# A change to a kernel

A Trainium2 kernel in Tile for eight cores. Each change is traced through the code before it is run; then its result is given, and at the end why.

## The inputs

From the reference program:

~~~python
kernel_name = 'mk_seq_postln_d2_jaxref_r4_bee1ac'
~~~

The reference program's inputs, by name, type and shape, before any split over the cores:

~~~text
L0_attn_x: bfloat16 [4, 1024, 512]
L0_attn_wq: bfloat16 [512, 512]
L0_attn_wk: bfloat16 [512, 512]
L0_attn_wv: bfloat16 [512, 512]
L0_attn_wo: bfloat16 [512, 512]
L0_attn_bo: bfloat16 [512]
L0_ffn_W1: bfloat16 [2048, 512]
L0_ffn_b1: bfloat16 [2048]
L0_ffn_W2: bfloat16 [512, 2048]
L0_ffn_b2: bfloat16 [512]
L1_attn_Wq: bfloat16 [512, 512]
L1_attn_bq: bfloat16 [512]
L1_attn_Wk: bfloat16 [512, 512]
L1_attn_bk: bfloat16 [512]
L1_attn_Wv: bfloat16 [512, 512]
L1_attn_bv: bfloat16 [512]
L1_attn_Wo: bfloat16 [512, 512]
L1_attn_bo: bfloat16 [512]
L1_ffn_W0: bfloat16 [2048, 512]
L1_ffn_bias0: bfloat16 [2048]
L1_ffn_W1: bfloat16 [512, 2048]
L1_ffn_bias1: bfloat16 [512]
~~~

## The kernel

This version passes the check below.

~~~python
import math
import numpy as np
from concourse import mybir, bass, bass_isa
from concourse.libnrt import get_dma_mask_from_physical, PhysicalAddress, logical_to_physical_core_id
F32 = mybir.dt.float32
BF = mybir.dt.bfloat16
FP16 = mybir.dt.float16
ALU = mybir.AluOpType
AF = mybir.ActivationFunctionType
AX = mybir.AxisListType
GROUPS = [list(range(8))]
ALL8 = ("core_a", "core_b", "hbm")
def input_shard_spec():
    return {
        "L0_attn_x": (("core_a", "core_b"), None, None),
        "L0_attn_wq": (None, "hbm"),
        "L0_attn_wk": (None, "hbm"),
        "L0_attn_wv": (None, "hbm"),
        "L0_ffn_W1": (ALL8, None),
        "L0_ffn_W2": (None, ALL8),
        "L1_attn_Wq": (ALL8, None),
        "L1_attn_Wk": (ALL8, None),
        "L1_attn_Wv": (ALL8, None),
        "L1_attn_Wo": (ALL8, None),
        "L1_ffn_W0": (ALL8, None),
        "L1_ffn_W1": (None, ALL8),
    }
class Peers:
    def __init__(self, tc):
        self.tc = tc
    def arms(self):
        return self.tc.SwitchCoreId([mybir.EngineType.Pool], n=128)
    @staticmethod
    def target(arm, rank):
        d = logical_to_physical_core_id(
            arm.logical - arm.logical % 8 + rank, arm.node_id_4, trn_type="TRN2")
        mask = get_dma_mask_from_physical(int(arm) % 128, d)
        return PhysicalAddress.from_phys(d), mask
    @staticmethod
    def incoming(arm, ranks):
        n = 0
        base = arm.logical - arm.logical % 8
        for r in ranks:
            s = logical_to_physical_core_id(base + r, arm.node_id_4, trn_type="TRN2")
            d = logical_to_physical_core_id(arm.logical, arm.node_id_4, trn_type="TRN2")
            n += bin(get_dma_mask_from_physical(s, d)).count("1")
        return n
def kernel(tc, ins, outs):
    nc = tc.nc
    out = outs[0]
    pid = nc.partition_id()
    half = pid % 2
    PE, ACT, DVE, POOL, SP = nc.tensor, nc.scalar, nc.vector, nc.gpsimd, nc.sync
    SCALE = 1.0 / math.sqrt(32.0)
    MAGIC = 12582912.0
    peers = Peers(tc)
    decay = np.exp(-np.arange(1024, dtype=np.float64) / 1024.0)
    dk = decay.reshape(2, 2, 2, 128).transpose(1, 3, 0, 2).reshape(2, 128, 4)
    dec_dram = nc.inline_tensor(
        np.ascontiguousarray(np.concatenate([dk, 1e-6 / dk], axis=2).astype(np.float32)), name="decay_tab")
    eye = np.eye(128, dtype=np.float32)
    bf = mybir.dt.np(BF)
    eyeb_dram = nc.inline_tensor(eye.astype(bf), name="eyeb_tab")
    cm = np.where(np.arange(128)[:, None] <= np.arange(128)[None, :], 3.0e38, 0.0)
    cm_dram = nc.inline_tensor(cm.astype(bf), name="cmask_tab")
    bm = np.zeros((128, 132), dtype=np.float32)
    for j in range(4):
        bm[j * 32:(j + 1) * 32, j * 32:(j + 1) * 32] = 1.0
        bm[j * 32:(j + 1) * 32, 128 + j] = 1.0
    f32_dram = nc.inline_tensor(np.ascontiguousarray(np.concatenate([eye, bm, bm], axis=1)), name="f32_tab")
    with tc.sbuf_pool(name="const", bufs=1) as cst, \
         tc.sbuf_pool(name="wts", bufs=1) as wp, \
         tc.manual_schedule(engines={mybir.EngineType.PE, mybir.EngineType.Activation, mybir.EngineType.DVE}):
        at_cm = tc.sbuf_pool(name="attn", bufs=1)
        at = at_cm.__enter__()
        pool = {}
        ps_cm = tc.psum_pool(name="ps1", bufs=1)
        pool["p"] = ps_cm.__enter__()
        bufs = {"s": 3, "a": 1, "m": 1}
        def psS(shape, dt, name):
            return pool["p"].tile(shape, dt, tag="s", bufs=bufs["s"], name=name)
        def psA(shape, dt, name):
            return pool["p"].tile(shape, dt, tag="a", bufs=bufs["a"], name=name)
        def psM(shape, dt, name):
            return pool["p"].tile(shape, dt, tag="m", bufs=bufs["m"], name=name)
        xin = at.tile([128, 8, 512], BF, name="xin")
        xd = ins["L0_attn_x"]
        def load_x(eng, t0, n):
            eng.dma_start(out=xin[:, t0:t0 + n, :],
                          in_=xd[0, t0 * 128:(t0 + n) * 128, :].rearrange("(t p) d -> p t d", p=128))
        wq = at.tile([128, 4, 256], BF, name="wq")
        wk = at.tile([128, 4, 256], BF, name="wk")
        wv = at.tile([128, 4, 256], BF, name="wv")
        w1n = at.tile([128, 2, 512], BF, name="w1n")
        w2n = at.tile([128, 4, 256], BF, name="w2n")
        qkn = wp.tile([128, 512], BF, name="qkn")
        von = wp.tile([128, 512], BF, name="von")
        f0n = wp.tile([128, 2, 512], BF, name="f0n")
        f1n = wp.tile([128, 4, 256], BF, name="f1n")
        identb = cst.tile([128, 128], BF, name="identb")
        cmask = cst.tile([128, 128], BF, name="cmask")
        f32t = cst.tile([128, 392], F32, name="f32t")
        identf = f32t[:, 0:128]
        bmask = f32t[:, 128:392].rearrange("p (a b) -> p a b", a=2)
        def load_c(eng, tl, nm):
            eng.dma_start(out=tl[:], in_=ins[nm][:, :].rearrange("(c p) d -> p c d", p=128))
        load_x(SP, 0, 2)
        ACT.dma_start(out=identb[:], in_=eyeb_dram[:, :])
        load_c(ACT, wk, "L0_attn_wk")
        load_c(SP, wq, "L0_attn_wq")
        load_c(ACT, w1n, "L0_ffn_W1")
        load_x(SP, 2, 2)
        load_c(ACT, w2n, "L0_ffn_W2")
        load_c(SP, wv, "L0_attn_wv")
        SP.dma_start(out=cmask[:], in_=cm_dram[:, :])
        SP.dma_start(out=f32t[:], in_=f32_dram[:, :])
        load_x(SP, 4, 2)
        load_x(SP, 6, 2)
        SP.dma_start(out=qkn[0:64, :], in_=ins["L1_attn_Wq"][:, :])
        SP.dma_start(out=qkn[64:128, :], in_=ins["L1_attn_Wk"][:, :])
        SP.dma_start(out=von[0:64, :], in_=ins["L1_attn_Wv"][:, :])
        SP.dma_start(out=von[64:128, :], in_=ins["L1_attn_Wo"][:, :])
        load_c(SP, f0n, "L1_ffn_W0")
        load_c(SP, f1n, "L1_ffn_W1")
        bst = cst.tile([36, 128], BF, name="bstage")
        SP.dma_start(out=bst[0:16, :], in_=ins["L0_ffn_b1"][:].rearrange("(c p) -> c p", p=128))
        SP.dma_start(out=bst[16:32, :], in_=ins["L1_ffn_bias0"][:].rearrange("(c p) -> c p", p=128))
        SP.dma_start(out=bst[32:36, :], in_=ins["L1_attn_bq"][:].rearrange("(c p) -> c p", p=128))
        wo = wp.tile([128, 4, 512], BF, name="wo")
        wod = ins["L0_attn_wo"]
        SP.dma_start(out=wo[:, 0:2, :], in_=wod[bass.ds(half * 256, 256), :].rearrange("(c p) d -> p c d", p=128))
        SP.dma_start(out=wo[:, 2:4, :], in_=wod[bass.ds(256 - half * 256, 256), :].rearrange("(c p) d -> p c d", p=128))
        xown = wp.tile([128, 4, 512], BF, name="xown")
        for q in range(2):
            SP.dma_start(out=xown[:, 2 * q:2 * q + 2, :],
                         in_=xd[0, bass.ds(half * 256 + q * 512, 256), :].rearrange("(t p) d -> p t d", p=128))
        brow = cst.tile([1, 5, 512], BF, name="brow")
        for i, nm in enumerate(("L0_attn_bo", "L1_attn_bk", "L1_attn_bv", "L1_attn_bo", "L1_ffn_bias1")):
            SP.dma_start(out=brow[:, i, :], in_=ins[nm][None, :])
        b2bc = cst.tile([128, 512], BF, name="b2bc")
        SP.dma_start(out=b2bc[:], in_=ins["L0_ffn_b2"][:].partition_broadcast(128))
        dtab = cst.tile([128, 8], F32, name="dtab")
        SP.dma_start(out=dtab[:], in_=dec_dram[bass.ds(half, 1), :, :].rearrange("o p c -> (o p) c"))
        ACT.preload_act_table_set("natural_log_exp_and_others")
        ones = cst.tile([128, 512], BF, name="ones")
        DVE.memset(ones[:], 1.0)
        zeros = cst.tile([1, 32], BF, name="zeros")
        DVE.memset(zeros[:], 0.0)
        onesf = cst.tile([128, 128], F32, name="onesf")
        DVE.memset(onesf[:], 1.0)
        epsc = cst.tile([128, 3], F32, name="epsc")
        DVE.memset(epsc[:, 0:1], 1e-5)
        DVE.memset(epsc[:, 1:2], MAGIC)
        DVE.memset(epsc[:, 2:3], -0.5)
        def warm(n):
            pw = psS([128, 512], F32, "warm")
            for _ in range(n):
                PE.matmul(pw[:], lhsT=ones[:, 0:128], rhs=ones[:], start=True, stop=True)
        warm(7)
        xT = at.tile([128, 4, 1024], BF, name="xT")
        KQ = at.tile([128, 2, 2, 1024], BF, name="KQ")
        V = at.tile([128, 8, 256], BF, name="V")
        def make_xT(ch, eng):
            pt = psM([128, 4, 2, 128], BF, "xtp")
            for t in range(2):
                for c in range(4):
                    PE.transpose(pt[:, c, t, :], xin[:, 2 * ch + t, c * 128:(c + 1) * 128], identb[:])
            eng(xT[:, :, ch * 256:(ch + 1) * 256], pt[:].rearrange("p c t w -> p c (t w)"))
        part = {}
        def proj_KQ(g, ch, k, eng=None, psX=psM):
            if k == 0:
                part["kq"] = psX([128, 2, 256], F32, "projT")
            ps = part["kq"]
            for c in range(4):
                PE.matmul(ps[:, k, :], lhsT=(wk, wq)[k][:, c, g * 128:(g + 1) * 128],
                          rhs=xT[:, c, ch * 256:(ch + 1) * 256], start=(c == 0), stop=(c == 3))
            if k:
                (eng or DVE.tensor_copy)(KQ[:, g, :, ch * 256:(ch + 1) * 256], ps[:])
        def proj_V(ch, t, eng=None):
            if t == 0:
                part["v"] = psM([128, 2, 256], F32, "projV")
            ps = part["v"]
            for c in range(4):
                PE.matmul(ps[:, t, :], lhsT=xT[:, c, (2 * ch + t) * 128:(2 * ch + t + 1) * 128],
                          rhs=wv[:, c, :], start=(c == 0), stop=(c == 3))
            if t:
                (eng or DVE.tensor_copy)(V[:, 2 * ch:2 * ch + 2, :], ps[:])
        def gather(dst, src, stream):
            with tc.collective(replica_groups=GROUPS, stream=stream, shared_outs=[dst[:]], sems=1) as cc:
                inc = cc.remote_dma_broadcast_einops(dst[:], src[:], remote_sem=cc.sems[0], repeat="R p f -> S p R f")
                cc.wait_inc(cc.sems[0], inc, acquire=[dst[:]])
        am = cst.tile([128, 2], F32, name="am")
        amg = cst.tile([128, 8, 2], F32, name="amg")
        dl = cst.tile([128, 2], F32, name="dl")
        dl2 = cst.tile([128, 2], F32, name="dl2")
        dlb = cst.tile([128, 4], F32, name="dlb")
        sh1 = wp.tile([128, 2048], BF, name="sh1")
        sh2 = wp.tile([128, 1024], BF, name="sh2")
        WF = wp.tile([128, 8, 2048], BF, name="WF")
        WA = wp.tile([128, 8, 1024], BF, name="WA")
        T = [at.tile([128, 1024], BF, name="T%d" % i) for i in range(2)]
        wflat = [w1n[:].rearrange("p a b -> p (a b)"), w2n[:].rearrange("p a b -> p (a b)")]
        cp = cst.tile([128, 4], F32, name="cp")
        cnts = cst.tile([1, 4], F32, name="cnts")
        cng = cst.tile([1, 8, 4], F32, name="cng")
        al = cst.tile([1, 4], F32, name="al")
        aln = cst.tile([1, 2, 2], F32, name="aln")
        alb = cst.tile([128, 4], F32, name="alb")
        bcolf = cst.tile([128, 36], F32, name="bcolf")
        def absmax(i):
            DVE.tensor_reduce(am[:, i:i + 1], wflat[i], axis=AX.X, op=ALU.max, apply_absolute_value=True)
        scr = cst.tile([128, 4], F32, name="scr")
        POOL.memset(scr[:], 1.0)
        def pool_pow(after):
            POOL.tensor_scalar(scr[0:1, 0:1], after, 0.0, 1.0, op0=ALU.mult, op1=ALU.add)
            POOL.tensor_tensor(scr[0:1, 1:2], scr[0:1, 0:1], epsc[0:1, 2:3], op=ALU.pow)
        def pool_reduce(after):
            POOL.tensor_scalar(scr[:, 2:3], after, 0.0, None, op0=ALU.mult)
            POOL.partition_all_reduce(scr[:, 3:4], scr[:, 2:3], 128, bass_isa.ReduceOp.max)
        def absmax_send():
            gather(amg, am, "amax")
        def thresholds():
            DVE.tensor_reduce(dl[:], amg[:].rearrange("p r k -> p k r"), axis=AX.X, op=ALU.max)
            POOL.partition_all_reduce(dl2[:], dl[:], 128, bass_isa.ReduceOp.max)
            pool_pow(dl2[0:1, 0:1])
            DVE.tensor_scalar(dlb[:, 0:2], dl2[:], 0.05, None, op0=ALU.mult)
            DVE.tensor_scalar(dlb[:, 2:4], dl2[:], -0.05, None, op0=ALU.mult)
        def ternarize(i):
            A = at.tile([128, 1024], BF, name="mA", tag="mA")
            B = at.tile([128, 1024], BF, name="mB", tag="mB")
            DVE.tensor_scalar(A[:], wflat[i], dlb[:, i:i + 1], None, op0=ALU.is_gt)
            DVE.tensor_scalar(B[:], wflat[i], dlb[:, 2 + i:3 + i], None, op0=ALU.is_lt)
            DVE.tensor_tensor(T[i][:], A[:], B[:], op=ALU.subtract)
        def trans_block(dst_aps, src_aps, eng=None):
            pt = psM([128, len(src_aps), 128], BF, "wtp")
            for j, s in enumerate(src_aps):
                PE.transpose(pt[:, j, :], s, identb[:])
            (eng or DVE.tensor_copy)(dst_aps, pt[:])
        def wf1():
            trans_block(sh1[:, 0:1024].rearrange("p (c k) -> p c k", c=8),
                        [T[0][:, h * 512 + c * 128:h * 512 + (c + 1) * 128] for c in range(4) for h in range(2)])
        def wf2():
            trans_block(sh1[:, 1024:2048].rearrange("p (h k) -> p h k", h=8),
                        [T[1][:, o * 256 + h * 128:o * 256 + (h + 1) * 128] for h in range(2) for o in range(4)])
            gather(WF, sh1, "wf")
        s2 = sh2[:].rearrange("p (c m) -> p c m", c=4)
        def wa1():
            trans_block(s2[:, :, 0:128], [qkn[:, c * 128:(c + 1) * 128] for c in range(4)])
        def wa2():
            trans_block(s2[:, :, 128:256], [von[:, c * 128:(c + 1) * 128] for c in range(4)])
            gather(WA, sh2, "wa")
        def wg():
            trans_block(sh3[:, 0:1024].rearrange("p (c k) -> p c k", c=8),
                        [f0n[:, h, c * 128:(c + 1) * 128] for c in range(4) for h in range(2)], ACT.copy)
            trans_block(sh3[:, 1024:2048].rearrange("p (c k) -> p c k", c=8),
                        [f1n[:, o, h * 128:(h + 1) * 128] for h in range(2) for o in range(4)], ACT.copy)
            gather(WG, sh3, "wg")
        def count(i):
            pq = psM([128, 2, 128], F32, "pq")
            for k, src in ((0, wflat[i]), (1, T[i][:])):
                for j in range(8):
                    PE.matmul(pq[:, k, :], lhsT=T[i][:, j * 128:(j + 1) * 128], rhs=src[:, j * 128:(j + 1) * 128],
                              start=(j == 0), stop=(j == 7))
            P = at.tile([128, 2, 128], F32, name="mP")
            DVE.tensor_tensor(P[:], pq[:], identf[:, None, :].to_broadcast([128, 2, 128]), op=ALU.mult)
            DVE.tensor_reduce(cp[:, 2 * i:2 * i + 2], P[:], axis=AX.X, op=ALU.add)
        def count_send():
            pc = psM([1, 4], F32, "pcnt")
            PE.matmul(pc[:], lhsT=onesf[:, 0:1], rhs=cp[:], start=True, stop=True)
            DVE.tensor_copy(cnts[:], pc[:])
            gather(cng, cnts, "cnt")
        def alphas():
            DVE.tensor_reduce(al[:], cng[:].rearrange("p r k -> p k r"), axis=AX.X, op=ALU.add)
            alv = al[:].rearrange("p (i k) -> p i k", k=2)
            DVE.tensor_scalar(aln[:, :, 1:2], alv[:, :, 1:2], 1.0, None, op0=ALU.max)
            DVE.reciprocal(aln[:, :, 1:2], aln[:, :, 1:2])
            DVE.tensor_tensor(aln[:, :, 0:1], alv[:, :, 0:1], aln[:, :, 1:2], op=ALU.mult)
        def alphas_b():
            pal = psM([128, 4], F32, "pal")
            PE.matmul(pal[:], lhsT=onesf[0:1, :], rhs=aln[:].rearrange("p i k -> p (i k)"), start=True, stop=True)
            DVE.tensor_copy(alb[:], pal[:])
        def bias_cols():
            pbc = psM([128, 36], BF, "pbc")
            PE.transpose(pbc[:], bst[:], identb[0:36, 0:36])
            DVE.tensor_copy(bcolf[:], pbc[:])
        x1 = wp.tile([128, 4, 512], FP16, name="x1")
        x1T = wp.tile([128, 4, 512], FP16, name="x1T")
        lnp = wp
        lnst = {}
        def ln_bn(src, k):
            st6 = lnp.tile([128, 6], F32, name="bst6", bufs=4)
            DVE.bn_stats(st6[:], src)
            mv = lnp.tile([128, 2], F32, name="bmv", bufs=4)
            DVE.bn_aggr(mv[:], st6[:])
            lnst[k] = [mv, lnp.tile([128, 1], F32, name="brs", bufs=4)]
        def ln_rs(k, how):
            mv, rs = lnst[k]
            if how == "lnexp":
                ACT.activation(rs[:], mv[:, 1:2], AF.Ln, bias=epsc[:, 0:1])
                ACT.activation(rs[:], rs[:], AF.Exp, scale=-0.5)
            elif how == "rsqrt":
                ACT.activation(rs[:], mv[:, 1:2], AF.Abs_reciprocal_sqrt, bias=epsc[:, 0:1])
            else:
                POOL.tensor_scalar(rs[:], mv[:, 1:2], 1e-5, None, op0=ALU.add)
                POOL.tensor_tensor(rs[:], rs[:], epsc[:, 2:3], op=ALU.pow)
        def ln_ap(dst, src, k):
            mv, rs = lnst[k]
            DVE.tensor_scalar(dst, src, mv[:, 0:1], rs[:], op0=ALU.subtract, op1=ALU.mult)
        def ln_all(dst, src, k, how):
            ln_bn(src, k)
            ln_rs(k, how)
            ln_ap(dst, src, k)
        def transp(dst, src, ident, dt, t, eng):
            pt = psM([128, 4, 128], dt, "trp")
            for c in range(4):
                PE.transpose(pt[:, c, :], src[:, c * 128:(c + 1) * 128], ident[:])
            eng(dst[:, :, t * 128:(t + 1) * 128], pt[:])
        identh = cst.tile([128, 128], FP16, name="identh")
        ctx = at.tile([128, 4, 2, 256], BF, name="ctx")
        cx = wp.tile([128, 2, 4, 256], BF, name="cx")
        def exchange_ctx(qh):
            with tc.collective(replica_groups=GROUPS, stream="ctx%d" % qh, shared_outs=[cx[:, qh, 2:4, :]], sems=1) as cc:
                for arm in peers.arms():
                    me = arm.logical % 8
                    pa, mask = peers.target(arm, me ^ 1)
                    cc.remote_dma(cx[:, qh, 2:4, :], ctx[:, 2 * qh + 1 - me % 2, :, :], remote_sem=cc.sems[0],
                                  pid=pa.pnc, routing_id=pa.rid, dma_engine_mask=mask)
                    cc.wait_inc(cc.sems[0], peers.incoming(arm, [me ^ 1]), acquire=[cx[:, qh, 2:4, :]])
            DVE.tensor_copy(cx[:, qh, 0:2, :].rearrange("p g w -> p (g w)"),
                            ctx[:, bass.ds(half + 2 * qh, 1), :, :].rearrange("p o g w -> p (o g w)"))
        wops = {}
        def wo_mm(t, parts=(0, 1)):
            q, w = t // 2, t % 2
            if 0 in parts:
                ps = wops[t] = psM([128, 512], F32, "wops")
                PE.matmul(ps[:], lhsT=ones[0:1, 0:128], rhs=brow[:, 0, :], start=True, stop=False)
                PE.matmul(ps[:], lhsT=identb[:], rhs=xown[:, t, :], start=False, stop=False)
            ps = wops[t]
            for c in [2 * z + y for z in parts for y in range(2)]:
                PE.matmul(ps[:], lhsT=cx[:, q, c, w * 128:(w + 1) * 128], rhs=wo[:, c, :], start=False, stop=(c == 3))
        steps = [(g, qc, kp) for qc in range(4) for g in range(2) for kp in range(qc + 1)]
        Pt = {}
        def scores(i):
            g, qc, kp = steps[i]
            diag = kp == qc
            wid = 384 if diag else 512
            sts = [psS([128, 2, 512], F32, "st") for hp in range(2)]
            for k in range(2):
                off = 128 if diag and k else 0
                for h in range(4):
                    r = h * 32
                    PE.matmul(sts[h // 2][:, h % 2, k * 256:k * 256 + 256 - off],
                              lhsT=KQ[r:r + 32, g, 0, (2 * kp + k) * 128:(2 * kp + k + 1) * 128],
                              rhs=KQ[r:r + 32, g, 1, qc * 256 + off:(qc + 1) * 256],
                              start=True, stop=True, tile_position=(r, 0))
            for hp in range(2):
                P = Pt[i, hp] = at.tile([128, 2, 512], BF, name="P", bufs=6)
                ACT.activation(P[:, :, 0:wid], sts[hp][:, :, 0:wid], AF.Exp, scale=SCALE)
        def causal(i):
            g, qc, kp = steps[i]
            if kp == qc:
                for hp in range(2):
                    Pv = Pt[i, hp][:].rearrange("p h (k w) -> p h k w", k=2)[:, :, :, 0:128]
                    DVE.tensor_tensor(Pv, Pv, cmask[:, None, None, :].to_broadcast([128, 2, 2, 128]), op=ALU.min)
        rng = at.tile([128, 8], F32, name="rng")
        rng1 = at.tile([128, 2], F32, name="rng1")
        unsafe = at.tile([1, 2], mybir.dt.int32, name="unsafe")
        def check_range(qh):
            DVE.tensor_reduce(rng1[:, qh:qh + 1], rng[:, 4 * qh:4 * qh + 4], axis=AX.X, op=ALU.max)
            pr = psM([1, 128], F32, "prng")
            PE.transpose(pr[:], rng1[:, qh:qh + 1], identf)
            rm = at.tile([1, 1], F32, name="rmax", bufs=2)
            DVE.tensor_reduce(rm[:], pr[:], axis=AX.X, op=ALU.max)
            DVE.tensor_scalar(unsafe[:, qh:qh + 1], rm[:], 40.0, None, op0=ALU.is_gt)
        def shifted_softmax(qh):
            flag = nc.values_load(unsafe[0:1, qh:qh + 1], min_val=0, max_val=1)
            with tc.If(flag != 0):
                pl = psM([128, 128], BF, "plow")
                PE.transpose(pl[:], cmask[:], identb[:])
                lim = at.tile([128, 896], BF, name="lim", tag="lim")
                DVE.memset(lim[:, 0:384], 1.5e38)
                DVE.memset(lim[:, 512:896], -1.5e38)
                DVE.tensor_scalar(lim[:, 384:512], pl[:], -1.5e38, None, op0=ALU.add)
                Qz = at.tile([128, 4, 128], BF, name="fbQ")
                DVE.memset(Qz[:], 0.0)
                with tc.For_i(0, 8, 1) as i:
                    shifted_block(qh, i // 2, i % 2, lim, Qz)
        KQf = KQ[:].rearrange("p g k w -> p (g k w)")
        ctxf = ctx[:].rearrange("p c g w -> p (c g w)")
        def shifted_block(qh, t, g, lim, Qz):
            nk = 4 * (qh + 1)
            Ks = at.tile([128, 1024], BF, name="fbK")
            Vs = at.tile([128, 8, 128], BF, name="fbV")
            DVE.tensor_copy(Ks[:, 0:nk * 128], KQf[:, bass.ds(g * 2048, nk * 128)])
            DVE.tensor_copy(Vs[:, 0:nk, :], V[:, 0:nk, bass.ds(g * 128, 128)])
            for h in range(4):
                DVE.tensor_copy(Qz[h * 32:h * 32 + 32, h, :],
                                KQf[h * 32:h * 32 + 32, bass.ds(g * 2048 + t * 128 + (1024 + qh * 512), 128)])
            po = psM([128, 128], F32, "sqo")
            for h in range(4):
                r = h * 32
                sq = psS([128, 2, 512], F32, "sq")
                for j in range(qh + 1):
                    PE.matmul(sq[:, j, :], lhsT=Qz[:, h, :], rhs=Ks[:, j * 512:(j + 1) * 512], start=True, stop=True)
                flat = sq[:].rearrange("p a b -> p (a b)")[:, 0:nk * 128]
                DVE.tensor_tensor(sq[:, qh, :], sq[:, qh, :], lim[:, bass.ds(384 - t * 128, 512)], op=ALU.min)
                mx = at.tile([128, 4], F32, name="fbm", bufs=2)
                DVE.tensor_reduce(mx[:, 0:1], flat, axis=AX.X, op=ALU.max)
                DVE.tensor_scalar(mx[:, 1:2], mx[:, 0:1], -SCALE, None, op0=ALU.mult)
                Pq = at.tile([128, 1024], BF, name="fbP", tag="mA")
                ACT.activation(Pq[:, 0:nk * 128], flat, AF.Exp, bias=mx[:, 1:2], scale=SCALE)
                DVE.tensor_reduce(mx[:, 2:3], Pq[:, 0:nk * 128], axis=AX.X, op=ALU.add)
                DVE.reciprocal(mx[:, 3:4], mx[:, 2:3])
                DVE.tensor_scalar(Pq[:, 0:nk * 128], Pq[:, 0:nk * 128], mx[:, 3:4], None, op0=ALU.mult)
                pt = psS([128, 8, 128], BF, "sqT")
                for j in range(nk):
                    PE.transpose(pt[:, j, :], Pq[:, j * 128:(j + 1) * 128], identb[:])
                PT = at.tile([128, 8, 128], BF, name="fbT", tag="mB")
                DVE.tensor_copy(PT[:, 0:nk, :], pt[:, 0:nk, :])
                for j in range(nk):
                    PE.matmul(po[r:r + 32, :], lhsT=Vs[:, j, r:r + 32], rhs=PT[:, j, :],
                              start=(j == 0), stop=(j == nk - 1), tile_position=(0, r))
            DVE.tensor_copy(ctxf[:, bass.ds((t // 2) * 512 + (t % 2) * 128 + g * 256 + qh * 1024, 128)], po[:])
        cur = {}
        def values(i):
            g, qc, kp = steps[i]
            diag = kp == qc
            if kp == 0:
                cur["acc"] = psA([128, 2, 256], F32, "acc")
                for h in range(4):
                    PE.matmul(cur["acc"][h * 32:(h + 1) * 32].rearrange("p a b -> p (a b)"), lhsT=zeros[0:1, :],
                              rhs=ones[0:1, :], start=True, stop=False, tile_position=(0, h * 32))
            acc = cur["acc"]
            for w in range(2):
                for k in range(2):
                    off = 128 if diag and k else 0
                    for h in range(4):
                        PE.matmul(acc[h * 32:(h + 1) * 32, w, off:256],
                                  lhsT=ones[:, 0:32] if w else V[:, 2 * kp + k, g * 128 + h * 32:g * 128 + (h + 1) * 32],
                                  rhs=Pt[i, h // 2][:, h % 2, k * 256:k * 256 + 256 - off],
                                  start=False, stop=(diag and k == 1 and w == 1), tile_position=(0, h * 32))
            if diag:
                src = at.tile([128, 2, 256], F32, name="accS", bufs=2)
                DVE.tensor_copy(src[:], acc[:])
                rec = at.tile([128, 256], F32, name="rec", bufs=2)
                lns = at.tile([128, 256], F32, name="lns", bufs=2)
                def rec_():
                    ACT.activation(lns[:], src[:, 1, :], AF.Ln)
                    ACT.activation(rec[:], lns[:], AF.Exp, scale=-1.0)
                def ctx_():
                    DVE.tensor_reduce(rng[:, 2 * qc + g:2 * qc + g + 1], lns[:], axis=AX.X, op=ALU.max,
                                      apply_absolute_value=True)
                    DVE.tensor_tensor(ctx[:, qc, g, :], src[:, 0, :], rec[:], op=ALU.mult)
                late.append((rec_, ctx_))
        dcopy, acopy = DVE.tensor_copy, ACT.copy
        def wo_out(t):
            z = at.tile([128, 512], F32, name="zS", bufs=2)
            DVE.tensor_copy(z[:], wops[t][:])
            wops[t] = z
            ln_bn(z[:], t)
        def ln_apw(t):
            ln_ap(x1[:, t, :], wops[t][:], t)
        late = []
        def U(f, *a, **k):
            return lambda: f(*a, **k)
        def kq(g, ch, eng=None, psX=psM):
            proj_KQ(g, ch, 0, eng, psX)
            proj_KQ(g, ch, 1, eng, psX)
        def vv(ch, eng=None):
            proj_V(ch, 0, eng)
            proj_V(ch, 1, eng)
        fill = {
            0: [U(vv, 0), U(kq, 1, 1), U(absmax, 0)],
            1: [U(vv, 1), U(absmax, 1)],
            2: [U(absmax_send), U(make_xT, 2, dcopy)],
            3: [U(kq, 0, 2)],
            4: [U(kq, 1, 2)],
            5: [U(vv, 2)],
            6: [U(thresholds), U(make_xT, 3, dcopy), U(ternarize, 0)],
            7: [U(bias_cols), U(kq, 0, 3), U(ternarize, 1)],
            8: [U(check_range, 0), U(shifted_softmax, 0), U(exchange_ctx, 0), U(wf1)],
            9: [U(wf2)],
            10: [U(kq, 1, 3)],
            11: [U(vv, 3)],
            12: [U(count, 0)],
            13: [U(count, 1)],
            14: [U(count_send), U(wo_mm, 0), U(wo_out, 0)],
            15: [U(wo_mm, 1), U(ln_rs, 0, "lnexp"), U(wo_out, 1), U(dcopy, identh[:], identb[:]), U(ln_apw, 0)],
            16: [U(ln_rs, 1, "lnexp"), U(ln_apw, 1), U(transp, x1T, x1[:, 0, :], identh, FP16, 0, dcopy)],
            17: [U(transp, x1T, x1[:, 1, :], identh, FP16, 1, dcopy)],
            18: [],
            19: [U(alphas)],
            20: [U(alphas_b)],
        }
        make_xT(0, dcopy)
        kq(0, 0, acopy, psS)
        kq(1, 0, dcopy, psS)
        scores(0)
        make_xT(1, dcopy)
        kq(0, 1, dcopy)
        n = len(steps)
        later = []
        for i in range(n + 1):
            if i + 1 < n:
                scores(i + 1)
            if i < n:
                causal(i)
            todo, late[:] = list(late), []
            for r_, _ in todo:
                r_()
            if i:
                values(i - 1)
            for c_ in later:
                c_()
            later = [c_ for _, c_ in todo]
            for f in fill.get(i, ()):
                f()
        for c_ in later:
            c_()
        for r_, c_ in late:
            r_()
            c_()
        check_range(1)
        shifted_softmax(1)
        exchange_ctx(1)
        at_cm.__exit__(None, None, None)
        ps_cm.__exit__(None, None, None)
        ps_cm = tc.psum_pool(name="ps2", bufs=1, reuse_waits="tile")
        pool["p"] = ps_cm.__enter__()
        bufs.update({"s": 2, "a": 2, "m": 2})
        lt_cm = tc.sbuf_pool(name="late", bufs=1, reuse_waits="tile")
        wk_ = lt_cm.__enter__()
        def xr(name, dt):
            return wk_.tile([128, 4, 512], dt, name=name)
        def xt(name, dt):
            return wk_.tile([128, 4, 512], dt, name=name, tag="xt", bufs=2)
        WF1 = WF[:, :, 0:1024].rearrange("p r (c h) -> p r c h", c=4)
        WF2 = WF[:, :, 1024:2048].rearrange("p r (h o) -> p r h o", h=2)
        hT = wk_.tile([128, 16, 512], FP16, name="hT")
        sh3 = wk_.tile([128, 2048], BF, name="sh3")
        WG = wk_.tile([128, 8, 2048], BF, name="WG")
        def ffn1(xTt, W1v, bias0, scale, hf, r2):
            ps = psS([128, 4, 256], F32, "f1ps")
            for k in range(4):
                for c in range(4):
                    PE.matmul(ps[:, k, :], lhsT=W1v[:, r2 * 2 + k // 2, c, (k % 2) * 128:(k % 2 + 1) * 128],
                              rhs=xTt[:, c, hf * 256:(hf + 1) * 256], start=(c == 0), stop=(c == 3))
            for k in range(4):
                i = r2 * 4 + k
                ACT.activation(hT[:, i, hf * 256:(hf + 1) * 256], ps[:, k, :], AF.Gelu,
                               bias=bcolf[:, bias0 + i:bias0 + i + 1], scale=scale)
        ACT.preload_act_table(AF.Gelu)
        a1 = alb[:, 0:1]
        ffn1(x1T, WF1, 0, a1, 0, 0)
        wa1()
        ffn1(x1T, WF1, 0, a1, 0, 1)
        wa2()
        wo_mm(2)
        wo_mm(3)
        ln_all(x1[:, 2, :], wops[2][:], 2, "pool")
        ffn1(x1T, WF1, 0, a1, 0, 2)
        ln_all(x1[:, 3, :], wops[3][:], 3, "pool")
        transp(x1T, x1[:, 2, :], identh, FP16, 2, dcopy)
        ffn1(x1T, WF1, 0, a1, 0, 3)
        transp(x1T, x1[:, 3, :], identh, FP16, 3, dcopy)
        pool_reduce(lnst[3][1][:])
        for r2 in range(4):
            ffn1(x1T, WF1, 0, a1, 1, r2)
        ACT.preload_act_table(AF.Abs_reciprocal_sqrt)
        y = wk_.tile([128, 4, 512], F32, name="y")
        ym = cst.tile([128, 4], F32, name="ym")
        for t in range(4):
            ps = psA([128, 512], F32, "f2ps")
            for i in range(16):
                PE.matmul(ps[:], lhsT=hT[:, i, t * 128:(t + 1) * 128], rhs=WF2[:, i // 2, i % 2, :],
                          start=(i == 0), stop=(i == 15))
            DVE.scalar_tensor_tensor(y[:, t, :], ps[:], alb[:, 2:3], b2bc[:], op0=ALU.mult, op1=ALU.add)
            DVE.tensor_reduce(ym[:, t:t + 1], y[:, t, :], axis=AX.X, op=ALU.max, apply_absolute_value=True)
        yg = cst.tile([128, 8, 4], F32, name="yg")
        gather(yg, ym, "ymax")
        yl = cst.tile([128, 1], F32, name="yl")
        DVE.tensor_reduce(yl[:], yg[:], axis=AX.XY, op=ALU.max)
        ysb = cst.tile([128, 4], F32, name="ysb")
        POOL.partition_all_reduce(ysb[:, 3:4], yl[:], 128, bass_isa.ReduceOp.max)
        ps_cm.__exit__(None, None, None)
        ps_cm = tc.psum_pool(name="ps3", bufs=1, reuse_waits="tile")
        pool["p"] = ps_cm.__enter__()
        def psK(shape, dt, name):
            return pool["p"].tile(shape, dt, tag="k", bufs=3, name=name)
        def psT(shape, dt, name):
            return pool["p"].tile(shape, dt, tag="t", bufs=2, name=name)
        def psZ(shape, dt, name):
            return pool["p"].tile(shape, dt, tag="z", bufs=3, name=name)
        def warmK(n):
            pw = psK([128, 512], F32, "warmK")
            for _ in range(n):
                PE.matmul(pw[:], lhsT=ones[:, 0:128], rhs=ones[:], start=True, stop=True)
        warmK(1)
        psM_ = psM
        psM = psT
        wg()
        zps = {}
        def z_x1(t):
            zps[t] = psZ([128, 512], F32, "zps")
            PE.matmul(zps[t][:], lhsT=identh[:], rhs=x1[:, t, :], start=True, stop=False)
        z_x1(0)
        z_x1(1)
        z_x1(2)
        warmK(8)
        DVE.tensor_scalar(ysb[:, 0:1], ysb[:, 3:4], 1.0 / 7.0, 1e-8, op0=ALU.mult, op1=ALU.add)
        DVE.reciprocal(ysb[:, 1:2], ysb[:, 0:1])
        pool_pow(ysb[0:1, 3:4])
        dhi = cst.tile([128, 128], BF, name="dhi")
        hib = cst.tile([128, 1], BF, name="hib")
        dlo = cst.tile([128, 128], BF, name="dlo")
        def diag_scale():
            DVE.tensor_scalar(dhi[:], identf, ysb[:, 0:1], None, op0=ALU.mult)
            DVE.tensor_copy(hib[:], ysb[:, 0:1])
            DVE.tensor_tensor(ysb[:, 2:3], ysb[:, 0:1], hib[:], op=ALU.subtract)
            DVE.tensor_scalar(dlo[:], identf, ysb[:, 2:3], None, op0=ALU.mult)
        x2, x2T = xr("x2", BF), xt("x2T", BF)
        WAv = WA[:].rearrange("p r (c m) -> p r c m", c=4)
        Kr = wk_.tile([128, 4, 512], BF, name="Kr")
        Vr = wk_.tile([128, 4, 4, 132], BF, name="Vr")
        POOL.memset(Vr[:, :, :, 128:132], 1.0)
        qts = {}
        def q_act(t):
            yt = y[:, t, :]
            ACT.activation(yt, yt, AF.Identity, bias=epsc[:, 1:2], scale=ysb[:, 1:2])
        def q_dve(t):
            qt = qts[t] = wk_.tile([128, 512], BF, name="qt", bufs=4)
            DVE.tensor_scalar(qt[:], y[:, t, :], MAGIC, 7.0, op0=ALU.subtract, op1=ALU.min)
            DVE.tensor_scalar(qt[:], qt[:], -7.0, None, op0=ALU.max)
        def z_q(t):
            PE.matmul(zps[t][:], lhsT=dhi[:], rhs=qts[t][:], start=False, stop=False)
            PE.matmul(zps[t][:], lhsT=dlo[:], rhs=qts[t][:], start=False, stop=True)
        kvps = {}
        def kv(t, k):
            ps = kvps[t, k] = psK([128, 512], F32, "kvps")
            b0, m0 = ((1, 64), (2, 128))[k]
            PE.matmul(ps[:], lhsT=ones[0:1, 0:128], rhs=brow[:, b0, :], start=True, stop=False)
            for c in range(4):
                PE.matmul(ps[:], lhsT=x2T[:, c, t * 128:(t + 1) * 128],
                          rhs=WAv[:, :, c, m0:m0 + 64], start=False, stop=(c == 3))
        def k_out(t):
            ACT.activation(Kr[:, t, :], kvps[t, 0][:], AF.Relu, scale=dtab[:, t:t + 1])
        def v_out(t):
            DVE.tensor_copy(Vr[:, t, :, 0:128], kvps[t, 1][:].rearrange("p (m k) -> p m k", m=4))
        def x2_T(t):
            transp(x2T, x2[:, t, :], identb, BF, t, acopy)
        def bn(t):
            ln_bn(zps[t][:], t)
            ln_rs(t, "rsqrt")
        def ap(t):
            ln_ap(x2[:, t, :], zps[t][:], t)
        q_act(0)
        q_act(1)
        q_act(2)
        diag_scale()
        q_dve(0)
        z_q(0)
        q_dve(1)
        z_q(1)
        bn(0)
        q_act(3)
        q_dve(2)
        ap(0)
        z_q(2)
        warmK(1)
        bn(1)
        x2_T(0)
        z_x1(3)
        warmK(2)
        q_dve(3)
        ap(1)
        kv(0, 0)
        bn(2)
        x2_T(1)
        z_q(3)
        k_out(0)
        ap(2)
        kv(0, 1)
        kv(1, 0)
        bn(3)
        x2_T(2)
        k_out(1)
        v_out(0)
        ap(3)
        kv(1, 1)
        kv(2, 0)
        x2_T(3)
        k_out(2)
        v_out(1)
        kv(2, 1)
        v_out(2)
        kv(3, 0)
        k_out(3)
        kv(3, 1)
        v_out(3)
        QTl = wk_.tile([128, 4, 512], BF, name="QTl")
        def q_proj(m):
            ps = psK([128, 512], F32, "qps")
            for c in range(4):
                for k in range(2):
                    PE.matmul(ps[k * 64:(k + 1) * 64, :], lhsT=WAv[:, 2 * m + k, c, 0:64], rhs=x2T[:, c, :],
                              start=(c == 0), stop=(c == 3), tile_position=(0, k * 64))
            ACT.activation(QTl[:, m, :], ps[:], AF.Relu, bias=bcolf[:, 32 + m:33 + m])
        q_proj(0)
        kvp = wk_.tile([128, 4, 132], F32, name="kvp")
        for mp in range(2):
            pk = psZ([128, 2, 132], F32, "pk")
            for mm in range(2):
                m = mp * 2 + mm
                for t in range(4):
                    PE.matmul(pk[:, mm, :], lhsT=Kr[:, t, m * 128:(m + 1) * 128], rhs=Vr[:, t, m, :],
                              start=(t == 0), stop=(t == 3))
            DVE.tensor_tensor(kvp[:, mp * 2:mp * 2 + 2, :], pk[:], bmask, op=ALU.mult)
        kvr = wk_.tile([128, 4, 132], F32, name="kvr")
        with tc.collective(replica_groups=GROUPS, stream="kv", shared_outs=[kvr[:]], sems=1) as cc:
            for arm in peers.arms():
                me = arm.logical % 8
                pa, mask = peers.target(arm, me ^ 1)
                cc.remote_dma(kvr[:], kvp[:], remote_sem=cc.sems[0],
                              pid=pa.pnc, routing_id=pa.rid, dma_engine_mask=mask)
                cc.wait_inc(cc.sems[0], peers.incoming(arm, [me ^ 1]), acquire=[kvr[:]])
        for m in range(1, 4):
            q_proj(m)
        warmK(2)
        kvb = wk_.tile([128, 4, 132], BF, name="kvb")
        DVE.tensor_tensor(kvb[:], kvp[:], kvr[:], op=ALU.add)
        aoT = xt("aoT", BF)
        x3, x3T = xr("x3", FP16), xt("x3T", FP16)
        pd = psT([128, 4, 16], F32, "dps")
        for t in range(4):
            for m in range(4):
                PE.matmul(pd[:, t, m * 4:(m + 1) * 4], lhsT=QTl[:, m, t * 128:(t + 1) * 128],
                          rhs=kvb[:, m, 128:132], start=True, stop=True)
        npss = []
        for t in range(4):
            ps = (psZ if t == 3 else psK)([128, 512], F32, "nps")
            npss.append(ps)
            for m in range(4):
                PE.matmul(ps[:, m * 128:(m + 1) * 128], lhsT=QTl[:, m, t * 128:(t + 1) * 128],
                          rhs=kvb[:, m, 0:128], start=True, stop=True)
        rd = wk_.tile([128, 4, 16, 1], F32, name="rd")
        DVE.tensor_tensor(rd[:, :, :, 0], pd[:], dtab[:, 4:8, None].to_broadcast([128, 4, 16]), op=ALU.add)
        DVE.reciprocal(rd[:, :, :, 0], rd[:, :, :, 0])
        aos = []
        for t in range(4):
            ao = wk_.tile([128, 16, 32], BF, name="ao", bufs=4)
            DVE.tensor_tensor(ao[:], npss[t][:].rearrange("p (h k) -> p h k", k=32),
                              rd[:, t].to_broadcast([128, 16, 32]), op=ALU.mult)
            aos.append(ao)
        pos = {}
        def ao_T(t):
            transp(aoT, aos[t][:].rearrange("p h k -> p (h k)"), identb, BF, t, acopy)
        def lwo_a(t):
            po = pos[t] = psZ([128, 512], F32, "lwo")
            PE.matmul(po[:], lhsT=ones[0:1, 0:128], rhs=brow[:, 3, :], start=True, stop=False)
            PE.matmul(po[:], lhsT=identb[:], rhs=x2[:, t, :], start=False, stop=False)
        def lwo_b(t):
            for c in range(4):
                PE.matmul(pos[t][:], lhsT=aoT[:, c, t * 128:(t + 1) * 128], rhs=WAv[:, :, c, 192:256],
                          start=False, stop=(c == 3))
        def bn3(t, how):
            ln_bn(pos[t][:], t)
            ln_rs(t, how)
        def ap3(t):
            ln_ap(x3[:, t, :], pos[t][:], t)
        WG1 = WG[:, :, 0:1024].rearrange("p r (c h) -> p r c h", c=4)
        WG2 = WG[:, :, 1024:2048].rearrange("p r (h o) -> p r h o", h=2)
        lwo_a(0)
        lwo_a(1)
        ao_T(0)
        warmK(1)
        ao_T(1)
        lwo_b(0)
        ao_T(2)
        lwo_b(1)
        bn3(0, "rsqrt")
        ao_T(3)
        lwo_a(2)
        lwo_b(2)
        ap3(0)
        bn3(1, "rsqrt")
        ap3(1)
        transp(x3T, x3[:, 0, :], identh, FP16, 0, acopy)
        bn3(2, "pool")
        lwo_a(3)
        lwo_b(3)
        transp(x3T, x3[:, 1, :], identh, FP16, 1, acopy)
        ap3(2)
        bn3(3, "pool")
        ap3(3)
        ACT.preload_act_table(AF.Gelu)
        ps_cm.__exit__(None, None, None)
        ps_cm = tc.psum_pool(name="ps4", bufs=1, reuse_waits="tile")
        pool["p"] = ps_cm.__enter__()
        psM = psM_
        ffn1(x3T, WG1, 16, 1.0, 0, 0)
        transp(x3T, x3[:, 2, :], identh, FP16, 2, dcopy)
        ffn1(x3T, WG1, 16, 1.0, 0, 1)
        transp(x3T, x3[:, 3, :], identh, FP16, 3, dcopy)
        ffn1(x3T, WG1, 16, 1.0, 0, 2)
        ffn1(x3T, WG1, 16, 1.0, 0, 3)
        for r2 in range(4):
            ffn1(x3T, WG1, 16, 1.0, 1, r2)
        ACT.preload_act_table(AF.Abs_reciprocal_sqrt)
        x4 = xr("x4", BF)
        fw = WF[:].rearrange("p (t a) d -> p t (a d)", t=4)
        for t in range(4):
            ps = psA([128, 512], F32, "g2ps")
            PE.matmul(ps[:], lhsT=ones[0:1, 0:128], rhs=brow[:, 4, :], start=True, stop=False)
            PE.matmul(ps[:], lhsT=identh[:], rhs=x3[:, t, :], start=False, stop=False)
            for i in range(16):
                PE.matmul(ps[:], lhsT=hT[:, i, t * 128:(t + 1) * 128], rhs=WG2[:, i // 2, i % 2, :],
                          start=False, stop=(i == 15))
            ln_all(x4[:, t, :], ps[:], t, "rsqrt")
            ft = fw[:, t, :].rearrange("p (r d) -> p r d", r=8)
            r0 = (t // 2) * 512 + (t % 2) * 128
            with tc.collective(replica_groups=GROUPS, stream="out%d" % t, shared_outs=[fw[:, t, :]], sems=1) as cc:
                for arm in tc.SwitchCoreId([mybir.EngineType.Pool, mybir.EngineType.SP], n=128):
                    me = arm.logical % 8
                    if me:
                        pa, mask = peers.target(arm, 0)
                        cc.remote_dma(ft[:, me, :], x4[:, t, :], remote_sem=cc.sems[0],
                                      pid=pa.pnc, routing_id=pa.rid, dma_engine_mask=mask)
                    else:
                        SP.dma_start(out=out[0, r0:r0 + 128, :], in_=x4[:, t, :])
                        cc.wait_entry_barrier(synchronizes=[fw[:, t, :]])
                        cc.wait_inc(cc.sems[0], peers.incoming(arm, range(1, 8)), acquire=[fw[:, t, :]])
                        SP.dma_start(out=out[1:4, r0:r0 + 128, :].rearrange("b w d -> w b d"), in_=ft[:, 2:8:2, :])
                        SP.dma_start(out=out[0:4, r0 + 256:r0 + 384, :].rearrange("b w d -> w b d"), in_=ft[:, 1:8:2, :])
        lt_cm.__exit__(None, None, None)
        ps_cm.__exit__(None, None, None)
~~~

## The check

Each version is built for the chip and then run in the instruction-level simulator with its race detector on. The run must end, and the outputs must be finite and agree with the reference within bounds. A version can fail by a data race, a semaphore race, a deadlock, NaN or inf, wrong values, a read of memory that it has not written, or a refusal by the build. The simulator fills memory that was never written with NaN and refuses most reads of bytes that still belong to an earlier tile. Tile gives a tile its slot at its first write; tiles of one tag take their slots in the order in which the code first writes them, while other ready work may be reordered; a deadlock over slots is found when the kernel is built.

## Change 1, to the kernel above

~~~diff
--- before.py
+++ after.py
@@ -316,6 +316,24 @@
                 PE.transpose(pt[:, c, :], src[:, c * 128:(c + 1) * 128], ident[:])
             eng(dst[:, :, t * 128:(t + 1) * 128], pt[:])
         identh = cst.tile([128, 128], FP16, name="identh")
+        WF1 = WF[:, :, 0:1024].rearrange("p r (c h) -> p r c h", c=4)
+        WF2 = WF[:, :, 1024:2048].rearrange("p r (h o) -> p r h o", h=2)
+        hT = wp.tile([128, 16, 512], FP16, name="hT")
+        f1 = {}
+        def ffn1_mm(xTt, W1v, hf, r2):
+            ps = f1[hf, r2] = psS([128, 4, 256], F32, "f1ps")
+            for k in range(4):
+                for c in range(4):
+                    PE.matmul(ps[:, k, :], lhsT=W1v[:, r2 * 2 + k // 2, c, (k % 2) * 128:(k % 2 + 1) * 128],
+                              rhs=xTt[:, c, hf * 256:(hf + 1) * 256], start=(c == 0), stop=(c == 3))
+        def ffn1_act(bias0, scale, hf, r2):
+            for k in range(4):
+                i = r2 * 4 + k
+                ACT.activation(hT[:, i, hf * 256:(hf + 1) * 256], f1[hf, r2][:, k, :], AF.Gelu,
+                               bias=bcolf[:, bias0 + i:bias0 + i + 1], scale=scale)
+        def ffn1(xTt, W1v, bias0, scale, hf, r2):
+            ffn1_mm(xTt, W1v, hf, r2)
+            ffn1_act(bias0, scale, hf, r2)
         ctx = at.tile([128, 4, 2, 256], BF, name="ctx")
         cx = wp.tile([128, 2, 4, 256], BF, name="cx")
         def exchange_ctx(qh):
@@ -365,8 +383,9 @@
         rng = at.tile([128, 8], F32, name="rng")
         rng1 = at.tile([128, 2], F32, name="rng1")
         unsafe = at.tile([1, 2], mybir.dt.int32, name="unsafe")
-        def check_range(qh):
+        def check_a(qh):
             DVE.tensor_reduce(rng1[:, qh:qh + 1], rng[:, 4 * qh:4 * qh + 4], axis=AX.X, op=ALU.max)
+        def check_b(qh):
             pr = psM([1, 128], F32, "prng")
             PE.transpose(pr[:], rng1[:, qh:qh + 1], identf)
             rm = at.tile([1, 1], F32, name="rmax", bufs=2)
@@ -383,11 +402,14 @@
                 DVE.tensor_scalar(lim[:, 384:512], pl[:], -1.5e38, None, op0=ALU.add)
                 Qz = at.tile([128, 4, 128], BF, name="fbQ")
                 DVE.memset(Qz[:], 0.0)
+                sq = psS([128, 2, 512], F32, "sq")
                 with tc.For_i(0, 8, 1) as i:
-                    shifted_block(qh, i // 2, i % 2, lim, Qz)
+                    shifted_block(qh, i // 2, i % 2, lim, Qz, sq)
+                if qh:
+                    ACT.preload_act_table(AF.Gelu)
         KQf = KQ[:].rearrange("p g k w -> p (g k w)")
         ctxf = ctx[:].rearrange("p c g w -> p (c g w)")
-        def shifted_block(qh, t, g, lim, Qz):
+        def shifted_block(qh, t, g, lim, Qz, sq):
             nk = 4 * (qh + 1)
             Ks = at.tile([128, 1024], BF, name="fbK")
             Vs = at.tile([128, 8, 128], BF, name="fbV")
@@ -396,10 +418,8 @@
             for h in range(4):
                 DVE.tensor_copy(Qz[h * 32:h * 32 + 32, h, :],
                                 KQf[h * 32:h * 32 + 32, bass.ds(g * 2048 + t * 128 + (1024 + qh * 512), 128)])
-            po = psM([128, 128], F32, "sqo")
             for h in range(4):
                 r = h * 32
-                sq = psS([128, 2, 512], F32, "sq")
                 for j in range(qh + 1):
                     PE.matmul(sq[:, j, :], lhsT=Qz[:, h, :], rhs=Ks[:, j * 512:(j + 1) * 512], start=True, stop=True)
                 flat = sq[:].rearrange("p a b -> p (a b)")[:, 0:nk * 128]
@@ -412,15 +432,17 @@
                 DVE.tensor_reduce(mx[:, 2:3], Pq[:, 0:nk * 128], axis=AX.X, op=ALU.add)
                 DVE.reciprocal(mx[:, 3:4], mx[:, 2:3])
                 DVE.tensor_scalar(Pq[:, 0:nk * 128], Pq[:, 0:nk * 128], mx[:, 3:4], None, op0=ALU.mult)
-                pt = psS([128, 8, 128], BF, "sqT")
+                pt = psM([128, 8, 128], BF, "sqT")
                 for j in range(nk):
                     PE.transpose(pt[:, j, :], Pq[:, j * 128:(j + 1) * 128], identb[:])
                 PT = at.tile([128, 8, 128], BF, name="fbT", tag="mB")
                 DVE.tensor_copy(PT[:, 0:nk, :], pt[:, 0:nk, :])
+                po = psM([128, 128], F32, "sqo")
                 for j in range(nk):
                     PE.matmul(po[r:r + 32, :], lhsT=Vs[:, j, r:r + 32], rhs=PT[:, j, :],
                               start=(j == 0), stop=(j == nk - 1), tile_position=(0, r))
-            DVE.tensor_copy(ctxf[:, bass.ds((t // 2) * 512 + (t % 2) * 128 + g * 256 + qh * 1024, 128)], po[:])
+                DVE.tensor_copy(ctxf[r:r + 32, bass.ds((t // 2) * 512 + (t % 2) * 128 + g * 256 + qh * 1024, 128)],
+                                po[r:r + 32, :])
         cur = {}
         def values(i):
             g, qc, kp = steps[i]
@@ -478,9 +500,9 @@
             5: [U(vv, 2)],
             6: [U(thresholds), U(make_xT, 3, dcopy), U(ternarize, 0)],
             7: [U(bias_cols), U(kq, 0, 3), U(ternarize, 1)],
-            8: [U(check_range, 0), U(shifted_softmax, 0), U(exchange_ctx, 0), U(wf1)],
-            9: [U(wf2)],
-            10: [U(kq, 1, 3)],
+            8: [U(check_a, 0), U(wf1)],
+            9: [U(check_b, 0), U(kq, 1, 3)],
+            10: [U(shifted_softmax, 0), U(exchange_ctx, 0), U(wf2)],
             11: [U(vv, 3)],
             12: [U(count, 0)],
             13: [U(count, 1)],
@@ -488,9 +510,9 @@
             15: [U(wo_mm, 1), U(ln_rs, 0, "lnexp"), U(wo_out, 1), U(dcopy, identh[:], identb[:]), U(ln_apw, 0)],
             16: [U(ln_rs, 1, "lnexp"), U(ln_apw, 1), U(transp, x1T, x1[:, 0, :], identh, FP16, 0, dcopy)],
             17: [U(transp, x1T, x1[:, 1, :], identh, FP16, 1, dcopy)],
-            18: [],
-            19: [U(alphas)],
-            20: [U(alphas_b)],
+            18: [U(alphas)],
+            19: [U(ffn1_mm, x1T, WF1, 0, 0), U(alphas_b)],
+            20: [U(ffn1_mm, x1T, WF1, 0, 1)],
         }
         make_xT(0, dcopy)
         kq(0, 0, acopy, psS)
@@ -520,9 +542,14 @@
         for r_, c_ in late:
             r_()
             c_()
-        check_range(1)
+        check_a(1)
+        check_b(1)
+        a1 = alb[:, 0:1]
+        ACT.preload_act_table(AF.Gelu)
+        ffn1_act(0, a1, 0, 0)
         shifted_softmax(1)
         exchange_ctx(1)
+        ffn1_act(0, a1, 0, 1)
         at_cm.__exit__(None, None, None)
         ps_cm.__exit__(None, None, None)
         ps_cm = tc.psum_pool(name="ps2", bufs=1, reuse_waits="tile")
@@ -534,26 +561,9 @@
             return wk_.tile([128, 4, 512], dt, name=name)
         def xt(name, dt):
             return wk_.tile([128, 4, 512], dt, name=name, tag="xt", bufs=2)
-        WF1 = WF[:, :, 0:1024].rearrange("p r (c h) -> p r c h", c=4)
-        WF2 = WF[:, :, 1024:2048].rearrange("p r (h o) -> p r h o", h=2)
-        hT = wk_.tile([128, 16, 512], FP16, name="hT")
         sh3 = wk_.tile([128, 2048], BF, name="sh3")
         WG = wk_.tile([128, 8, 2048], BF, name="WG")
-        def ffn1(xTt, W1v, bias0, scale, hf, r2):
-            ps = psS([128, 4, 256], F32, "f1ps")
-            for k in range(4):
-                for c in range(4):
-                    PE.matmul(ps[:, k, :], lhsT=W1v[:, r2 * 2 + k // 2, c, (k % 2) * 128:(k % 2 + 1) * 128],
-                              rhs=xTt[:, c, hf * 256:(hf + 1) * 256], start=(c == 0), stop=(c == 3))
-            for k in range(4):
-                i = r2 * 4 + k
-                ACT.activation(hT[:, i, hf * 256:(hf + 1) * 256], ps[:, k, :], AF.Gelu,
-                               bias=bcolf[:, bias0 + i:bias0 + i + 1], scale=scale)
-        ACT.preload_act_table(AF.Gelu)
-        a1 = alb[:, 0:1]
-        ffn1(x1T, WF1, 0, a1, 0, 0)
         wa1()
-        ffn1(x1T, WF1, 0, a1, 0, 1)
         wa2()
         wo_mm(2)
         wo_mm(3)
~~~

### Trace

1. The hunks in order.
   - `WF1`, `WF2` and `hT` move up. `hT` goes from the late pool to `wp`. `ffn1` is split into `ffn1_mm` (tag "s") and `ffn1_act`.
   - `check_range` becomes `check_a` and `check_b` (tag "m").
   - `sq` is taken once per `If`, and a Gelu preload follows the loop when `qh` is 1.
   - `pt` moves from tag "s" to "m". `po` is taken per head, and the `ctxf` copy goes head by head.
   - Fills 8, 9, 10, 18, 19 and 20 are rearranged.
   - After the loop come the Gelu preload and `ffn1_act`, with `ffn1_act(0, a1, 0, 1)` placed after `exchange_ctx(1)`. The late definitions and first two `ffn1` calls are removed.

2. SBUF: `hT` is 16*512*2 = 16384 bytes and now lives beside the attention pool.
   - const is about 11.7 KB.
   - `wp`: 6144 for the four weight tiles, 8192 for `wo` and `xown`, 6144 for `sh1` and `sh2`, 32768 for `WF`, 16384 for `WA`, 8192 for `x1` and `x1T`, 4096 for `cx`, 16384 for `hT`, plus small LN tiles. This is about 98.8 KB.
   - `at` is about 84 KB, P's six 2048-byte buffers included.
   - The sum is about 195 KB. The Trainium skill's SBUF page gives about 208 KiB usable, or 212992 bytes, so more than 15 KB remain. In the late phase `hT` only changes pool, so that total is unchanged.

3. PSUM in ps1: "s" has 3 slots of two banks, "a" one and "m" one, eight in all. `f1ps` [128,4,256] F32 is 4096 bytes, equal to `st`. The moved `pt` [128,8,128] BF is 2048 bytes, exactly the one bank of "m". No tag grows. Each `ps[:, k, :]` is 1024 bytes and stays inside one bank.

4. Who writes what `ffn1_mm` reads at fill 19?
   - `x1T` columns 0:256 come from `transp` t=0 at 16 and t=1 at 17.
   - `WF` comes from `gather(WF, sh1, "wf")`, now at 10, after `wf1` at 8 and `wf2` at 10 filled both halves of `sh1`. `ternarize` ran at 6 and 7.
   - `alb`, which `a1` names, is written by `alphas_b` at 19, after `alphas` at 18. That one reads `cng`, sent at 14.
   - `bcolf` is written at 7. `WF1` and `ffn1_mm` are defined ahead of the `fill` dictionary.
   Every operand has its writer earlier in the code.

5. Tag "s" along the loop. There are 2+4+6+8 = 20 steps, so `scores(19)` is issued at i=18.
   - i=0: `scores(1)` takes two slots, and its two Exp activations release them.
   - i=10: `scores(11)` is written and its Exps issued before the `If` takes `sq`, which therefore finds a slot.
   - i=19: no scores remain. `f1[0,0]` needs a slot released by an Exp already queued on ACT.
   - i=20: `f1[0,1]` needs another such slot.
   - After the loop, `ffn1_act(0, a1, 0, 0)` precedes the `If`. `f1[0,1]` stays live through it, so at most two of three slots are held when `sq` is first written.
   No release depends on a later instruction of a waiting engine.

6. Could the single "m" slot lock in `shifted_block`?
   - h=0: PE transposes into `pt`, DVE copies it to `PT`, then `po` takes the slot. PE multiplies from `PT`, and DVE copies `po[0:32]`.
   - h=1: `pt` waits for that copy, issued before it. The same holds at h=3 with r=96.
   - `pl` is read into `lim` before the loop, so it is released.
   `pt` and `po` are never open together. In the old code `po` was open across all heads, which would have locked here; the per-head `po` closes it.

7. Values of the new copy: `po[r:r + 32, :]` is the full matmul output at tile column r, started at j=0 and stopped at nk-1. It goes to `ctxf[r:r + 32, ...]` at the same free offset. Four copies cover 128 partitions. DVE may read PSUM fp32 and write bf16 to SBUF.

8. `sq` reused across heads: h=1's matmuls overwrite what h=0's Exp and `tensor_reduce` read. It is one tile, and Tile derives write-after-read dependencies from tile accesses. Its first write falls inside `For_i` although the handle is taken outside. The printed lines show no use after the loop, so a slot handed over at its end costs nothing. How the builder places that release is not printed.

9. Is the range check still in time? Step 5 (qc=1, g=1) gets its values at i=6, its `rec_` at i=7, and its `ctx_` among `later` at i=8, ahead of that fill. So `check_a(0)` reads four written columns of `rng`. `check_b` at 9 writes `unsafe`, and `values_load` follows at 10. `ctx` for qc 0 and 1 is complete by then. `exchange_ctx(0)` at 10 precedes `wo_mm(0)` at 14.

10. Earlier `kq(1, 3)` at 9 writes columns 768:1024 for g=1, first needed at step 16. Its input `xT` chunk 3 was made at 6. The fallback at 10 for `qh`=0 reads only K and Q columns 0:512. "mA" and "mB" were last used by `ternarize`, whose readers are queued.

11. Cross-core order: from fill 10 up to the pool exits the collectives run ctx0, wf, cnt, then ctx1, in the same order on each core. Does PE at 19 waiting for `WF` block a peer's send? That send needs `wf2` at 10, ahead of everything waiting on it. `alphas` at 18 likewise waits for sends made at 14. No cycle forms.

12. Activation tables: the `late` loop issues the last Ln and Exp before the Gelu preload. In the fallback Exp runs with Gelu active on entry; the ScalarE page of the Trainium skill says a back-end pass places a load before each activation that needs one. The added preload restores Gelu after the loop, so both paths leave the same set. The LNs for tiles 2 and 3 use "pool".

13. Pool exits: the last reader of a ps1 `f1ps` tile is `ffn1_act(0, a1, 0, 1)`, written before `ps_cm.__exit__`. `hT` sits in `wp`, so closing `at` does not touch it. `ffn1` for r2 = 2 and 3, then all of hf = 1, fills the remaining `hT` rows, so the f2 matmuls read 16 written chunks.

14. Weighing: space, slots, producers and collective order all close. The riskiest new access is `sq` in the fallback with `f1[0,1]` still live, closed by the third "s" slot and by `ffn1_act(0, a1, 0, 0)` standing before the `If`. The remaining doubt is the builder's handling of that tile in the loop. The forecast is that the version passes.

Verdict before the run: it passes the check (chance of passing: 81 in 100).

### Result

The version passed the check.

## Why change 1 passed

A near version deadlocked:

~~~text
concourse.bass_interp.DeadlockException: Deadlock detected!
Tile sq_1739 (needed by I-1709, BassTileConditionalBlock from kernel.py::396) is waiting for a slot of tag 's' of pool 'ps1' (bufs=3); only 1 of that tag's slots is held (by f1ps_1663), but this control-flow block can't start until as many are free as its body uses.
If the tiles on a line above must be live at the same time, raise bufs= for their tag or give some of them another tag.
Core 0, ins I-1868, BassTileSwitchBlock from kernel.py::341 deadlocked waiting for instruction I-1863, InstTensorCopy from kernel.py::444 to complete in instruction I-1868
[cut]
~~~

From that version to this one:

~~~diff
--- before.py
+++ after.py
@@ -403,11 +403,12 @@
                 Qz = at.tile([128, 4, 128], BF, name="fbQ")
                 DVE.memset(Qz[:], 0.0)
+                sq = psS([128, 2, 512], F32, "sq")
                 with tc.For_i(0, 8, 1) as i:
-                    shifted_block(qh, i // 2, i % 2, lim, Qz)
+                    shifted_block(qh, i // 2, i % 2, lim, Qz, sq)
                 if qh:
                     ACT.preload_act_table(AF.Gelu)
         KQf = KQ[:].rearrange("p g k w -> p (g k w)")
         ctxf = ctx[:].rearrange("p c g w -> p (c g w)")
-        def shifted_block(qh, t, g, lim, Qz):
+        def shifted_block(qh, t, g, lim, Qz, sq):
             nk = 4 * (qh + 1)
             Ks = at.tile([128, 1024], BF, name="fbK")
@@ -418,8 +419,6 @@
                 DVE.tensor_copy(Qz[h * 32:h * 32 + 32, h, :],
                                 KQf[h * 32:h * 32 + 32, bass.ds(g * 2048 + t * 128 + (1024 + qh * 512), 128)])
-            po = psM([128, 128], F32, "sqo")
             for h in range(4):
                 r = h * 32
-                sq = psS([128, 2, 512], F32, "sq")
                 for j in range(qh + 1):
                     PE.matmul(sq[:, j, :], lhsT=Qz[:, h, :], rhs=Ks[:, j * 512:(j + 1) * 512], start=True, stop=True)
@@ -434,13 +433,15 @@
                 DVE.reciprocal(mx[:, 3:4], mx[:, 2:3])
                 DVE.tensor_scalar(Pq[:, 0:nk * 128], Pq[:, 0:nk * 128], mx[:, 3:4], None, op0=ALU.mult)
-                pt = psS([128, 8, 128], BF, "sqT")
+                pt = psM([128, 8, 128], BF, "sqT")
                 for j in range(nk):
                     PE.transpose(pt[:, j, :], Pq[:, j * 128:(j + 1) * 128], identb[:])
                 PT = at.tile([128, 8, 128], BF, name="fbT", tag="mB")
                 DVE.tensor_copy(PT[:, 0:nk, :], pt[:, 0:nk, :])
+                po = psM([128, 128], F32, "sqo")
                 for j in range(nk):
                     PE.matmul(po[r:r + 32, :], lhsT=Vs[:, j, r:r + 32], rhs=PT[:, j, :],
                               start=(j == 0), stop=(j == nk - 1), tile_position=(0, r))
-            DVE.tensor_copy(ctxf[:, bass.ds((t // 2) * 512 + (t % 2) * 128 + g * 256 + qh * 1024, 128)], po[:])
+                DVE.tensor_copy(ctxf[r:r + 32, bass.ds((t // 2) * 512 + (t % 2) * 128 + g * 256 + qh * 1024, 128)],
+                                po[r:r + 32, :])
         cur = {}
         def values(i):
~~~

The place most easily broken is the fallback `If` for `qh` = 1, entered while `f1[0, 1]` still holds a slot of tag "s". Its reader, `ffn1_act(0, a1, 0, 1)`, is written after `shifted_softmax(1)` and `exchange_ctx(1)`.

The near version's message gives the deciding rule: a control-flow block cannot start until as many slots are free as its body uses. There `sq` was taken per head and `pt` ("sqT") also came from "s". One slot of three was held, so two were free and the block still waited; its body therefore counted as needing all three. The holder `f1ps_1663` is `f1[0, 1]`: the diff below the message leaves `ffn1_act(0, a1, 0, 0)` before the `If`, so `f1[0, 0]` has been read by then. Its reader stands behind the block on ACT, which closes the cycle. The `exchange_ctx` switch, waiting for the `ctxf` copy, hung behind it.

Now `sq = psS([128, 2, 512], F32, "sq")` stands once before `For_i`, and `pt = psM(...)` uses "m", so the body needs one "s" slot. `ffn1_act(0, a1, 0, 0)` precedes the `If`, so `f1[0, 0]` is released first and two slots are free.

Moving `pt` to the single "m" slot is safe because `po` is now taken after `pt` is copied to `PT`, and is copied out head by head.

On a chip. No chip run of this version is shown, and a pass in the simulator leaves that open.

The trace in hindsight. The forecast was right. Steps 5 and 6 decided it: step 5 bounds the held "s" slots at two, and step 6 shows that `pt` and `po` take turns in "m". The reason is incomplete, though. Step 5 counts a free slot only for the first write of `sq`, and misses that the block must find all its body's slots free before it starts, the rule in the message. That need fell from three to one, which is the real protection. Step 8 left the builder's handling of `sq` across the loop open as unprinted; the pass settles that this build accepts it.

To carry over. When a PSUM tile is kept live across a Tile `If` or loop and its reader comes after the block, count the slots of its tag that the whole body uses and check that as many are free before the block starts.
